# A change to a kernel

A Trainium2 kernel in raw Bass. Each change is traced through the code before it is run; then its result is given, and at the end why.

## The reference

~~~python
import numpy as np
import jax
import jax.numpy as jnp
def _softmax(x, axis=-1):
    return jax.nn.softmax(x, axis=axis)
def _gelu(x):
    return jax.nn.gelu(x, approximate=True)
def _silu(x):
    return jax.nn.silu(x)
def _sigmoid(x):
    return jax.nn.sigmoid(x)
def _layernorm(x, axis=-1, eps=1e-05):
    m = jnp.mean(x, axis=axis, keepdims=True)
    v = jnp.var(x, axis=axis, keepdims=True)
    return (x - m) / jnp.sqrt(v + eps)
def _scatter_add(tgt, idx, src, axis=0):
    return tgt.at[idx].add(src)
def _segment_sum(src, seg, n):
    return jax.ops.segment_sum(src, seg, n)
kernel_name = 'mk_rec_standalone_d1_rec_r8_12985b'
def setup_inputs(seed: int=0):
    np.random.seed(seed)
    _w = jnp.asarray
    def _rec_inputs():
        import jax
        import jax.numpy as jnp
        _rk = jax.random.key(seed)
        r_ids = jax.random.randint(jax.random.fold_in(_rk, 1), (512, 32, 20), 0, 12500, jnp.int32)
        r_lengths = jax.random.randint(jax.random.fold_in(_rk, 2), (512, 32), 0, 21, jnp.int32)
        return (r_ids, r_lengths)
    r_ids, r_lengths = _rec_inputs()
    def _L0_rec_setup():
        import jax, jax.numpy as jnp
        import numpy as np
        B, F, V, L, E = (512, 32, 12500, 20, 64)
        key = jax.random.key(seed)
        k1, k2, k3 = jax.random.split(key, 3)
        ids = jax.random.randint(k1, (B, F, L), 0, V, dtype=jnp.int64)
        lengths = jax.random.randint(k2, (B, F), 0, L + 1, dtype=jnp.int64)
        tables = jax.random.normal(k3, (F, V, E), dtype=jnp.float32) * 0.02
        return {'ids': ids, 'lengths': lengths, 'tables': tables}
    _L0_rec_all = _L0_rec_setup()
    _L0_rec_in = {k: v for k, v in _L0_rec_all.items() if k in ('tables',)}
    del _L0_rec_all
    return {'r_ids': r_ids, 'r_lengths': r_lengths, 'L0_rec_tables': _L0_rec_in['tables']}
def reference(r_ids, r_lengths, L0_rec_tables):
    import jax
    import jax.numpy as jnp
    def _L0_rec_ref(ids, lengths, tables):
        import jax, jax.numpy as jnp
        import numpy as np
        B, F, V, L, E = (512, 32, 12500, 20, 64)
        F_, V_, E_ = tables.shape
        Bq, _, L_ = ids.shape
        flat = tables.reshape(F_ * V_, E_)
        offs = jnp.arange(F_, dtype=ids.dtype)[None, :, None] * V_
        emb = flat[ids + offs]
        mask = (jnp.arange(L_) < lengths[..., None]).astype(emb.dtype)
        pooled = jnp.einsum('bfle,bfl->bfe', emb, mask)
        out = pooled.reshape(Bq, F_ * E_)
        return jnp.nan_to_num(out)
    y = _L0_rec_ref(r_ids, r_lengths, L0_rec_tables)
    return y
_drawn_inputs = setup_inputs
def setup_inputs(seed=0):
    import zlib
    import numpy as np
    out = dict(_drawn_inputs(seed))
    spreads = {}
    factors = {}
    for name, (base, spread) in spreads.items():
        noise = np.random.default_rng([zlib.crc32(name.encode()), seed]).standard_normal(out[name].shape)
        drawn = base * np.exp(spread * noise) if base else spread * noise
        out[name] = jnp.asarray(drawn.astype(out[name].dtype))
    for name, factor in factors.items():
        out[name] = (out[name] * factor).astype(out[name].dtype)
    return out
~~~

## The kernel

This version passes the check below.

~~~python
from contextlib import ExitStack
import concourse.bass as bass
from concourse import mybir
P = 128
SLOTS = 4
SKIP = 1 << 22
FMAX = 3.4028234663852886e38
ALU = mybir.AluOpType
F32 = mybir.dt.float32
I32 = mybir.dt.int32
AX_X = mybir.AxisListType.X
def build_embedding_bag(nc, ids, lengths, tables, out):
    B, F, L = ids.shape
    _, V, E = tables.shape
    BLOCKS = B // P
    TILES = BLOCKS * F
    STEPS = TILES // SLOTS
    assert B % P == 0 and F % SLOTS == 0 and F * V + SKIP < 1 << 24
    table_rows = tables.rearrange("f v e -> (f v) e")
    ids_rows = ids.rearrange("(k p) f l -> p k (f l)", p=P)
    length_rows = lengths.rearrange("(k p) f -> p k f", p=P)
    out_rows = out.rearrange("(k p) n -> k p n", p=P)
    with ExitStack() as ctx:
        def sb(name, shape, dt):
            return ctx.enter_context(nc.sbuf_tensor(name, shape, dt))
        def sem(name):
            return ctx.enter_context(nc.semaphore(name))
        id_tile = sb("id_tile", [P, BLOCKS, F * L], I32)
        len_tile = sb("len_tile", [P, BLOCKS, F], I32)
        first_row = sb("first_row", [P, F, L], I32)
        position = sb("position", [P, F, L], I32)
        masked = sb("masked", [P, F, L], I32)
        row_of = sb("row_of", [P, TILES, L], I32)
        row_now = sb("row_now", [P, SLOTS, L], I32)
        rows = sb("rows", [P, SLOTS, L * E], F32)
        pooled = sb("pooled", [P, BLOCKS, F * E], F32)
        clamped = sb("clamped", [P, F * E], F32)
        is_number = sb("is_number", [P, F * E], I32)
        result = sb("result", [P, BLOCKS, F * E], F32)
        ids_in = sem("ids_in")
        lengths_in = sem("lengths_in")
        iotas_done = sem("iotas_done")
        index_step = sem("index_step")
        buffer_ready = [sem(f"buffer_ready{s}") for s in range(SLOTS)]
        rows_in = [sem(f"rows_in{s}") for s in range(SLOTS)]
        fill_begun = sem("fill_begun")
        pooled_done = sem("pooled_done")
        clean_step = sem("clean_step")
        block_done = sem("block_done")
        stored = sem("stored")
        block = ctx.enter_context(nc.Block())
        @block.sync
        def _(sp):
            sp.dma_start(id_tile[:], ids_rows).then_inc(ids_in, 16)
            sp.dma_start(len_tile[:], length_rows).then_inc(lengths_in, 16)
            for k in range(BLOCKS):
                sp.wait_ge(block_done, k + 1)
                sp.dma_start(out_rows[k], result[:, k, :]).then_inc(stored, 16)
            sp.wait_ge(stored, 16 * BLOCKS)
        @block.gpsimd
        def _(pool):
            nc.gpsimd.iota(first_row[:], pattern=[[V, F], [0, L]], base=0, channel_multiplier=0).then_inc(iotas_done, 1)
            nc.gpsimd.iota(position[:], pattern=[[0, F], [1, L]], base=0, channel_multiplier=0).then_inc(iotas_done, 1)
            last_row = pool.to_reg(F * V - 1)
            with pool.Fori(0, STEPS) as step:
                for s in range(SLOTS):
                    pool.wait_ge(buffer_ready[s], step + 1)
                    pool.sem_inc(fill_begun, 1)
                    for l in range(L):
                        nc.gpsimd.indirect_dma_start(
                            out=rows[:, s, l * E:(l + 1) * E], out_offset=None, in_=table_rows,
                            in_offset=bass.IndirectOffsetOnAxis(ap=row_now[:, s, l:l + 1], axis=0),
                            bounds_check=last_row, oob_is_err=False).then_inc(rows_in[s], 16)
        @block.vector
        def _(dve):
            dve.wait_ge(iotas_done, 2)
            dve.wait_ge(ids_in, 16)
            dve.wait_ge(lengths_in, 16)
            n = 0
            for k in range(BLOCKS):
                idx = row_of[:, k * F:(k + 1) * F, :]
                lens = len_tile[:, k, :].unsqueeze(2).to_broadcast([P, F, L])
                nc.vector.tensor_tensor(masked[:], position[:], lens, ALU.is_ge).then_inc(index_step, 1)
                nc.vector.tensor_tensor(idx, id_tile[:, k, :].rearrange("p (f l) -> p f l", l=L), first_row[:],
                                        ALU.add).then_inc(index_step, 1)
                n += 2
                dve.wait_ge(index_step, n)
                nc.vector.scalar_tensor_tensor(out=idx, in0=masked[:], scalar=float(SKIP), in1=idx,
                                               op0=ALU.mult, op1=ALU.add).then_inc(index_step, 1)
                n += 1
                dve.wait_ge(index_step, n)
            for s in range(SLOTS):
                nc.vector.memset(rows[:, s, :], 0.0).then_inc(index_step, 1)
                n += 1
                dve.wait_ge(index_step, n)
                nc.vector.tensor_copy(row_now[:, s, :], row_of[:, s, :]).then_inc(buffer_ready[s], 1)
            def pool_tile(step, s):
                t = step * SLOTS + s
                dve.wait_ge(rows_in[s], (step + 1) * 16 * L)
                nc.vector.tensor_reduce(
                    out=pooled[:].rearrange("p k (f e) -> p (k f) e", e=E)[:, bass.ds(t, 1), :].rearrange("p a e -> p (a e)"),
                    in_=rows[:, s, :].rearrange("p (l e) -> p e l", e=E), axis=AX_X, op=ALU.add).then_inc(pooled_done, 1)
                dve.wait_ge(pooled_done, t + 1)
            with dve.Fori(0, STEPS - 1) as step:
                for s in range(SLOTS):
                    pool_tile(step, s)
                    nc.vector.memset(rows[:, s, :], 0.0).then_inc(index_step, 1)
                    dve.wait_ge(index_step, step * SLOTS + (n + s + 1))
                    nc.vector.tensor_copy(row_now[:, s, :],
                                          row_of[:, bass.ds((step + 1) * SLOTS + s, 1), :].rearrange("p a l -> p (a l)")
                                          ).then_inc(buffer_ready[s], 1)
            for s in range(SLOTS):
                pool_tile(STEPS - 1, s)
            c = 0
            for k in range(BLOCKS):
                nc.vector.memset(result[:, k, :], 0.0).then_inc(clean_step, 1)
                nc.vector.tensor_scalar(clamped[:], pooled[:, k, :], FMAX, -FMAX, ALU.min, ALU.max).then_inc(clean_step, 1)
                nc.vector.tensor_tensor(is_number[:], pooled[:, k, :], pooled[:, k, :], ALU.is_equal).then_inc(clean_step, 1)
                c += 3
                dve.wait_ge(clean_step, c)
                nc.vector.copy_predicated(result[:, k, :], is_number[:], clamped[:]).then_inc(block_done, 1)
                dve.wait_ge(block_done, k + 1)
_INS = ["r_ids", "r_lengths", "L0_rec_tables"]
def kernel(**inputs):
    import numpy as _np
    import concourse.bacc as _bacc
    from concourse import mybir as _mybir
    from concourse.bass_utils import run_bass_kernel_spmd as _run
    nc = _bacc.Bacc("TRN2", target_bir_lowering=False, num_devices=1)
    arrays, args = {}, []
    for name in _INS:
        a = _np.ascontiguousarray(inputs[name])
        arrays[f"in_{name}_dram"] = a
        args.append(nc.dram_tensor(f"in_{name}_dram", a.shape, _mybir.dt.from_np(a.dtype), kind="ExternalInput").ap())
    B, F, _ = inputs["r_ids"].shape
    E = inputs["L0_rec_tables"].shape[2]
    out = nc.dram_tensor("out_0_dram", (B, F * E), _mybir.dt.float32, kind="ExternalOutput").ap()
    build_embedding_bag(nc, *args, out)
    r = _run(nc, [arrays], core_ids=[0])
    return r.results[0]["out_0_dram"]
~~~

## The check

Each version is built for the chip and then run in the instruction-level simulator with its race detector on. The run must end, and the outputs must be finite and agree with the reference within bounds. A version can fail by a data race, a semaphore race, a deadlock, NaN or inf, wrong values, a read of memory that it has not written, or a refusal by the build. The simulator fills memory that was never written with NaN and refuses most reads of bytes that still belong to an earlier tile. The race detector takes semaphore waits and drains, with what follows from them, as order. Queue order serves between TensorE's matmuls and transposes, except in the row-tile case below; on another engine it does not order a compute instruction's write after an earlier compute instruction's read, whatever the distance. It also counts as data races, when nothing orders them, two engines on one PSUM bank and 32-partition quadrant, reads included; two matmuls from different row tiles of one tiling mode into one bank and quadrant; and two Pool instructions in which different Q7 cores both read or both write the same 16 partitions, the cores being counted from each operand's start partition. A wait on an engine's compute instruction covers its earlier compute instructions. Most reads of SBUF or PSUM bytes last written under another tensor's name are refused, padding included.

## Change 1, to the kernel above

~~~diff
--- before.py
+++ after.py
@@ -2,139 +2,441 @@
 import concourse.bass as bass
 from concourse import mybir
 P = 128
-SLOTS = 4
+M = 20
+ROUNDS = 4
+TRIO = 3
+GROUP = 2 * TRIO
+SETS = 3
+CHUNKS = 7
+PER_CHUNK = 6
+SLOTS = 3
+CLEAN = 256
+LAG = 2
 SKIP = 1 << 22
 FMAX = 3.4028234663852886e38
+MAGIC = 12582912.0
 ALU = mybir.AluOpType
+ACT = mybir.ActivationFunctionType
 F32 = mybir.dt.float32
+F16 = mybir.dt.float16
+BF16 = mybir.dt.bfloat16
 I32 = mybir.dt.int32
 AX_X = mybir.AxisListType.X
-def build_embedding_bag(nc, ids, lengths, tables, out):
+def geometry(B, V):
+    J = -(-V // P)
+    HALF = B // 2
+    return J, HALF, 1 + CHUNKS * PER_CHUNK
+def build_embedding_bag(nc, ids, lengths, tables, lookup_ids, lookup_lengths, lookup_place, ramps, fold, out):
     B, F, L = ids.shape
     _, V, E = tables.shape
+    J, HALF, GROUPS = geometry(B, V)
+    G = F - M
     BLOCKS = B // P
-    TILES = BLOCKS * F
-    STEPS = TILES // SLOTS
-    assert B % P == 0 and F % SLOTS == 0 and F * V + SKIP < 1 << 24
+    FPR = M // ROUNDS
+    PHASES = 2 * FPR
+    WIDE = J * TRIO
+    JC = J // CHUNKS
+    CE = JC * E
+    PADDED = GROUPS * GROUP
+    PIECES = G * E // CLEAN
+    assert BLOCKS == ROUNDS and M % ROUNDS == 0 and J % CHUNKS == 0 and JC % 2 == 0 and G % SLOTS == 0
+    assert PADDED >= HALF and TRIO * L <= 64 and WIDE <= 512 and HALF <= 256 and 2 * E == P
+    assert (M - 1) * V + J * P <= F * V and F * V + SKIP < 1 << 24
     table_rows = tables.rearrange("f v e -> (f v) e")
-    ids_rows = ids.rearrange("(k p) f l -> p k (f l)", p=P)
-    length_rows = lengths.rearrange("(k p) f -> p k f", p=P)
     out_rows = out.rearrange("(k p) n -> k p n", p=P)
+    half_rows = out.rearrange("(h k p) n -> h p k n", h=2, p=P)
     with ExitStack() as ctx:
         def sb(name, shape, dt):
             return ctx.enter_context(nc.sbuf_tensor(name, shape, dt))
+        def psum(name, shape, dt):
+            return ctx.enter_context(nc.psum_tensor(name, shape, dt))
         def sem(name):
             return ctx.enter_context(nc.semaphore(name))
-        id_tile = sb("id_tile", [P, BLOCKS, F * L], I32)
-        len_tile = sb("len_tile", [P, BLOCKS, F], I32)
-        first_row = sb("first_row", [P, F, L], I32)
-        position = sb("position", [P, F, L], I32)
-        masked = sb("masked", [P, F, L], I32)
-        row_of = sb("row_of", [P, TILES, L], I32)
+        counts = [sb(f"counts{h}", [P, J, PADDED], BF16) for h in range(2)]
+        table = sb("table", [P, 2, J * E], F32)
+        low = sb("low", [P, J * E], BF16)
+        onehot_p = sb("onehot_p", [P, SETS, P], BF16)
+        onehot_j = sb("onehot_j", [P, SETS, WIDE], BF16)
+        ramp = sb("ramp", [P, P + WIDE], F16)
+        place = sb("place", [P, 2], F32)
+        p_of = sb("p_of", [P, M * 2 * GROUPS], F32)
+        j_of = sb("j_of", [P, M * 2 * GROUPS], F32)
+        folder = sb("folder", [P, E], F32)
+        sums_sb = sb("sums_sb", [P, 2, HALF], F32)
+        clean = sb("clean", [P, 2, 2 * E], F32)
+        row_of = sb("row_of", [P, BLOCKS * G + SLOTS, L], I32)
         row_now = sb("row_now", [P, SLOTS, L], I32)
         rows = sb("rows", [P, SLOTS, L * E], F32)
-        pooled = sb("pooled", [P, BLOCKS, F * E], F32)
-        clamped = sb("clamped", [P, F * E], F32)
-        is_number = sb("is_number", [P, F * E], I32)
-        result = sb("result", [P, BLOCKS, F * E], F32)
-        ids_in = sem("ids_in")
-        lengths_in = sem("lengths_in")
+        gathered = sb("gathered", [P, G * E], F32)
+        gathered_clean = sb("gathered_clean", [P, G * E], F32)
+        zero = sb("zero", [P, CLEAN], F32)
+        is_nan = sb("is_nan", [P, CLEAN], I32)
+        N = M * 2 * GROUPS
+        scratch = counts[1][:].rearrange("p a b -> p (a b)").bitcast(I32)
+        at = [0]
+        def piece(n, dt=I32):
+            at[0] += n
+            v = scratch[:, at[0] - n:at[0]]
+            return v if dt == I32 else v.bitcast(dt)
+        look_id, look_len = piece(N), piece(N)
+        work_a, work_b = piece(N, F32), piece(N, F32)
+        id_tile = piece(BLOCKS * G * L).rearrange("p (k n) -> p k n", k=BLOCKS)
+        len_tile = piece(BLOCKS * G).rearrange("p (k n) -> p k n", k=BLOCKS)
+        first_row = piece(G * L).rearrange("p (f l) -> p f l", l=L)
+        position = piece(G * L).rearrange("p (f l) -> p f l", l=L)
+        masked = piece(G * L).rearrange("p (f l) -> p f l", l=L)
+        pairs = [psum(f"pairs{s}", [P, 2, 512], F32) for s in range(SETS)]
+        sums = psum("sums", [P, 2, 256], F32)
+        folded = psum("folded", [P, 2, 256], F32)
+        inputs_in = sem("inputs_in")
+        lookups_in = sem("lookups_in")
+        gather_in = sem("gather_in")
         iotas_done = sem("iotas_done")
-        index_step = sem("index_step")
+        table_in = [sem(f"table_in{c}") for c in range(CHUNKS)]
+        table_landed = sem("table_landed")
+        onehots_ready = [sem(f"onehots_ready{s}") for s in range(SETS)]
+        counted = [sem(f"counted{s}") for s in range(SETS)]
+        set_free = [sem(f"set_free{s}") for s in range(SETS)]
+        rest_done = sem("rest_done")
+        parts_ready = sem("parts_ready")
+        table_used = sem("table_used")
+        sums_done = sem("sums_done")
+        sums_saved = sem("sums_saved")
+        folded_done = sem("folded_done")
+        folded_read = sem("folded_read")
+        cleaned = sem("cleaned")
+        stored = [sem(f"stored{h}") for h in range(2)]
+        vec = sem("vec")
+        clean_step = sem("clean_step")
+        buffer_zeroed = sem("buffer_zeroed")
         buffer_ready = [sem(f"buffer_ready{s}") for s in range(SLOTS)]
+        fill_begun = sem("fill_begun")
         rows_in = [sem(f"rows_in{s}") for s in range(SLOTS)]
-        fill_begun = sem("fill_begun")
-        pooled_done = sem("pooled_done")
-        clean_step = sem("clean_step")
-        block_done = sem("block_done")
-        stored = sem("stored")
+        added = sem("added")
+        gathered_ready = sem("gathered_ready")
+        gathered_stored = sem("gathered_stored")
+        def set_of(ph, g):
+            return (ph + g) % SETS
+        def uses(rnd, ph, c, i, s):
+            per_round = sum(set_of(a, g) == s for a in range(PHASES) for g in range(GROUPS))
+            before = sum(set_of(a, g) == s for a in range(ph) for g in range(GROUPS))
+            inside = sum(set_of(ph, g) == s for g in range(1 + i))
+            return rnd * per_round + c * (PER_CHUNK // SETS) + (before + inside)
         block = ctx.enter_context(nc.Block())
         @block.sync
         def _(sp):
-            sp.dma_start(id_tile[:], ids_rows).then_inc(ids_in, 16)
-            sp.dma_start(len_tile[:], length_rows).then_inc(lengths_in, 16)
-            for k in range(BLOCKS):
-                sp.wait_ge(block_done, k + 1)
-                sp.dma_start(out_rows[k], result[:, k, :]).then_inc(stored, 16)
-            sp.wait_ge(stored, 16 * BLOCKS)
+            sp.dma_start(look_id, lookup_ids).then_inc(lookups_in, 16)
+            sp.dma_start(look_len, lookup_lengths).then_inc(lookups_in, 16)
+            sp.dma_start(ramp[:], ramps).then_inc(inputs_in, 16)
+            sp.dma_start(place[:], lookup_place).then_inc(inputs_in, 16)
+            sp.dma_start(folder[:], fold).then_inc(inputs_in, 16)
+            def load(f, c, wait=True):
+                if wait and c == CHUNKS - 1:
+                    sp.wait_ge(sums_done, 2 * f)
+                elif wait:
+                    sp.wait_ge(table_used, (f - 1) * (CHUNKS - 1) + (c + 1))
+                src = table_rows[bass.ds(f * V, J * P), :].rearrange("(p j) e -> p (j e)", j=J)
+                sp.dma_start(table[:, 0, c * CE:(c + 1) * CE], src[:, c * CE:(c + 1) * CE]).then_inc(table_in[c], 16)
+            def report(f, c):
+                sp.wait_ge(table_in[c], f * 16 + 16)
+                sp.sem_inc(table_landed, 1)
+            def store(f, h):
+                sp.wait_ge(cleaned, 2 * f + (h + 1))
+                dst = half_rows[h][:, :, bass.ds(f * E, E)]
+                sp.dma_start(dst, clean[:, h, :].rearrange("p (k e) -> p k e", e=E)).then_inc(stored[h], 16)
+            for c in range(CHUNKS):
+                load(0, c, wait=False)
+            for c in range(CHUNKS):
+                report(0, c)
+            with sp.Fori(1, M) as f:
+                for c in range(CHUNKS):
+                    load(f, c)
+                    if c:
+                        report(f, c - 1)
+                report(f, CHUNKS - 1)
+                store(f - 1, 0)
+                store(f - 1, 1)
+            store(M - 1, 0)
+            store(M - 1, 1)
+            for h in range(2):
+                sp.wait_ge(stored[h], 16 * M)
         @block.gpsimd
         def _(pool):
-            nc.gpsimd.iota(first_row[:], pattern=[[V, F], [0, L]], base=0, channel_multiplier=0).then_inc(iotas_done, 1)
-            nc.gpsimd.iota(position[:], pattern=[[0, F], [1, L]], base=0, channel_multiplier=0).then_inc(iotas_done, 1)
+            nc.gpsimd.iota(first_row, pattern=[[V, G], [0, L]], base=M * V, channel_multiplier=0).then_inc(iotas_done, 1)
+            nc.gpsimd.iota(position, pattern=[[0, G], [1, L]], base=0, channel_multiplier=0).then_inc(iotas_done, 1)
             last_row = pool.to_reg(F * V - 1)
-            with pool.Fori(0, STEPS) as step:
-                for s in range(SLOTS):
-                    pool.wait_ge(buffer_ready[s], step + 1)
+            with pool.Fori(0, ROUNDS) as rnd:
+                for t in range(G):
+                    s = t % SLOTS
+                    pool.wait_ge(buffer_ready[s], rnd * (G // SLOTS) + (t // SLOTS + 1))
                     pool.sem_inc(fill_begun, 1)
                     for l in range(L):
                         nc.gpsimd.indirect_dma_start(
                             out=rows[:, s, l * E:(l + 1) * E], out_offset=None, in_=table_rows,
                             in_offset=bass.IndirectOffsetOnAxis(ap=row_now[:, s, l:l + 1], axis=0),
                             bounds_check=last_row, oob_is_err=False).then_inc(rows_in[s], 16)
+        @block.scalar
+        def _(act):
+            ids_rows = ids[:, M:F, :].rearrange("(k p) f l -> p k (f l)", p=P)
+            len_rows = lengths[:, M:F].rearrange("(k p) f -> p k f", p=P)
+            act.dma_start(id_tile, ids_rows).then_inc(gather_in, 16)
+            act.dma_start(len_tile, len_rows).then_inc(gather_in, 16)
+            def save_counts(rnd, ph, c, i):
+                s = set_of(ph, i + 1)
+                g = PER_CHUNK * c + (i + 1)
+                act.wait_ge(counted[s], uses(rnd, ph, c, i, s) + 1)
+                dst = counts[ph % 2][:, :, bass.ds(g * GROUP, GROUP)].rearrange("p j (t b) -> p t j b", t=2)
+                src = pairs[s][:, :, 0:WIDE].rearrange("p t (j b) -> p t j b", b=TRIO)
+                nc.scalar.activation(dst, src, ACT.Copy).then_inc(set_free[s], 1)
+            def save_sums(q, h):
+                act.wait_ge(sums_done, q + 1)
+                nc.scalar.activation(sums_sb[:, h, :], sums[:, h, 0:HALF], ACT.Copy).then_inc(sums_saved, 1)
+            def store_gathered(rnd):
+                act.wait_ge(gathered_ready, rnd * PIECES + PIECES)
+                dst = out_rows[bass.ds(rnd, 1), :, M * E:F * E].rearrange("a p n -> (a p) n")
+                act.dma_start(dst, gathered_clean[:]).then_inc(gathered_stored, 16)
+            def round_(rnd, first):
+                for ph in range(PHASES):
+                    q = rnd * PHASES + ph
+                    save_counts(rnd, ph, 0, -1)
+                    if ph == 1 and not first:
+                        store_gathered(rnd - 1)
+                    with act.Fori(0, CHUNKS) as c:
+                        for i in range(PER_CHUNK - 1):
+                            save_counts(rnd, ph, c, i)
+                    if not (first and ph == 0):
+                        save_sums(q - 1, (ph - 1) % 2)
+            round_(0, True)
+            with act.Fori(1, ROUNDS) as rnd:
+                round_(rnd, False)
+            save_sums(2 * M - 1, 1)
+            store_gathered(ROUNDS - 1)
+            act.wait_ge(gathered_stored, 16 * ROUNDS)
+        @block.tensor
+        def _(pe):
+            pe.wait_ge(inputs_in, 48)
+            def count(rnd, ph, c, i):
+                s = set_of(ph, i + 1)
+                n = uses(rnd, ph, c, i, s)
+                pe.wait_ge(onehots_ready[s], n + 1)
+                if not (isinstance(n, int) and n == 0):
+                    pe.wait_ge(set_free[s], n)
+                for t in range(2):
+                    last = nc.tensor.matmul(pairs[s][:, t, 0:WIDE], onehot_p[64 * t:64 * t + 64, s, :],
+                                            onehot_j[64 * t:64 * t + 64, s, :], start=True, stop=True)
+                last.then_inc(counted[s], 1)
+            parts = table[:].bitcast(BF16).rearrange("p t (j e x) -> p t j e x", e=E, x=2)
+            def multiply(h, j0, j1, used):
+                for j in range(j0, j1):
+                    for x, part in enumerate((parts[:, 0, j, :, 1], parts[:, 1, j, :, 1],
+                                              low[:, j * E:(j + 1) * E])):
+                        n = 3 * j + x
+                        r = 64 * (n % 2)
+                        last = nc.tensor.matmul(sums[r:r + E, h, 0:HALF], part, counts[h][:, j, 0:HALF],
+                                                start=(n < 2), stop=(n >= 3 * J - 2))
+                if j1 == J:
+                    last.then_inc(sums_done, 1)
+                elif used:
+                    last.then_inc(table_used, 1)
+            def fold_sums(q, h):
+                pe.wait_ge(sums_saved, q + 1)
+                if not (isinstance(q, int) and q < 2):
+                    pe.wait_ge(cleaned, q - 1)
+                for k in range(HALF // P):
+                    last = nc.tensor.matmul(folded[:, h, k * E:(k + 1) * E], sums_sb[:, h, k * P:(k + 1) * P],
+                                            folder[:], start=True, stop=True)
+                last.then_inc(folded_done, 1)
+            def phase(rnd, ph, with_counts=True, with_products=True, with_fold=True):
+                q = rnd * PHASES + ph
+                h = (ph - 1) % 2
+                if with_counts:
+                    count(rnd, ph, 0, -1)
+                if with_products:
+                    for s in range(SETS):
+                        pe.wait_ge(set_free[s], uses(rnd, ph, 0, -2, s))
+                    if not (isinstance(q, int) and q < 3):
+                        pe.wait_ge(sums_saved, q - 2)
+                for c in range(CHUNKS):
+                    for i in range(PER_CHUNK):
+                        if with_counts:
+                            count(rnd, ph, c, i)
+                        if with_products and i % 3 == 2:
+                            if h == 0 and i == 2:
+                                pe.wait_ge(parts_ready, rnd * (FPR * CHUNKS) + ((ph - 1) // 2 * CHUNKS + c + 1))
+                            half = JC // 2
+                            j0 = c * JC + (i // 3) * half
+                            multiply(h, j0, j0 + half, used=(h == 1 and i == 5))
+                    if c == 0 and with_fold:
+                        fold_sums(q - 2, ph % 2)
+            for ph in range(PHASES):
+                phase(0, ph, with_products=ph >= 1, with_fold=ph >= 2)
+            with pe.Fori(1, ROUNDS) as rnd:
+                for ph in range(PHASES):
+                    phase(rnd, ph)
+            phase(ROUNDS, 0, with_counts=False)
+            fold_sums(2 * M - 1, 1)
         @block.vector
         def _(dve):
+            n = [0]
+            def step(ins):
+                n[0] += 1
+                ins.then_inc(vec, 1)
+                dve.wait_ge(vec, n[0])
+            nc.vector.memset(zero[:], 0.0)
+            nc.vector.memset(row_of[:, BLOCKS * G:, :], 0)
+            for s in range(SLOTS):
+                nc.vector.memset(rows[:, s, :], 0.0)
             dve.wait_ge(iotas_done, 2)
-            dve.wait_ge(ids_in, 16)
-            dve.wait_ge(lengths_in, 16)
-            n = 0
+            dve.wait_ge(gather_in, 32)
             for k in range(BLOCKS):
-                idx = row_of[:, k * F:(k + 1) * F, :]
-                lens = len_tile[:, k, :].unsqueeze(2).to_broadcast([P, F, L])
-                nc.vector.tensor_tensor(masked[:], position[:], lens, ALU.is_ge).then_inc(index_step, 1)
-                nc.vector.tensor_tensor(idx, id_tile[:, k, :].rearrange("p (f l) -> p f l", l=L), first_row[:],
-                                        ALU.add).then_inc(index_step, 1)
-                n += 2
-                dve.wait_ge(index_step, n)
-                nc.vector.scalar_tensor_tensor(out=idx, in0=masked[:], scalar=float(SKIP), in1=idx,
-                                               op0=ALU.mult, op1=ALU.add).then_inc(index_step, 1)
-                n += 1
-                dve.wait_ge(index_step, n)
-            for s in range(SLOTS):
-                nc.vector.memset(rows[:, s, :], 0.0).then_inc(index_step, 1)
-                n += 1
-                dve.wait_ge(index_step, n)
-                nc.vector.tensor_copy(row_now[:, s, :], row_of[:, s, :]).then_inc(buffer_ready[s], 1)
-            def pool_tile(step, s):
-                t = step * SLOTS + s
-                dve.wait_ge(rows_in[s], (step + 1) * 16 * L)
-                nc.vector.tensor_reduce(
-                    out=pooled[:].rearrange("p k (f e) -> p (k f) e", e=E)[:, bass.ds(t, 1), :].rearrange("p a e -> p (a e)"),
-                    in_=rows[:, s, :].rearrange("p (l e) -> p e l", e=E), axis=AX_X, op=ALU.add).then_inc(pooled_done, 1)
-                dve.wait_ge(pooled_done, t + 1)
-            with dve.Fori(0, STEPS - 1) as step:
-                for s in range(SLOTS):
-                    pool_tile(step, s)
-                    nc.vector.memset(rows[:, s, :], 0.0).then_inc(index_step, 1)
-                    dve.wait_ge(index_step, step * SLOTS + (n + s + 1))
-                    nc.vector.tensor_copy(row_now[:, s, :],
-                                          row_of[:, bass.ds((step + 1) * SLOTS + s, 1), :].rearrange("p a l -> p (a l)")
-                                          ).then_inc(buffer_ready[s], 1)
-            for s in range(SLOTS):
-                pool_tile(STEPS - 1, s)
-            c = 0
-            for k in range(BLOCKS):
-                nc.vector.memset(result[:, k, :], 0.0).then_inc(clean_step, 1)
-                nc.vector.tensor_scalar(clamped[:], pooled[:, k, :], FMAX, -FMAX, ALU.min, ALU.max).then_inc(clean_step, 1)
-                nc.vector.tensor_tensor(is_number[:], pooled[:, k, :], pooled[:, k, :], ALU.is_equal).then_inc(clean_step, 1)
-                c += 3
-                dve.wait_ge(clean_step, c)
-                nc.vector.copy_predicated(result[:, k, :], is_number[:], clamped[:]).then_inc(block_done, 1)
-                dve.wait_ge(block_done, k + 1)
-_INS = ["r_ids", "r_lengths", "L0_rec_tables"]
-def kernel(**inputs):
-    import numpy as _np
-    import concourse.bacc as _bacc
-    from concourse import mybir as _mybir
-    from concourse.bass_utils import run_bass_kernel_spmd as _run
-    nc = _bacc.Bacc("TRN2", target_bir_lowering=False, num_devices=1)
-    arrays, args = {}, []
-    for name in _INS:
-        a = _np.ascontiguousarray(inputs[name])
-        arrays[f"in_{name}_dram"] = a
-        args.append(nc.dram_tensor(f"in_{name}_dram", a.shape, _mybir.dt.from_np(a.dtype), kind="ExternalInput").ap())
-    B, F, _ = inputs["r_ids"].shape
-    E = inputs["L0_rec_tables"].shape[2]
-    out = nc.dram_tensor("out_0_dram", (B, F * E), _mybir.dt.float32, kind="ExternalOutput").ap()
+                idx = row_of[:, k * G:(k + 1) * G, :]
+                lens = len_tile[:, k, :].unsqueeze(2).to_broadcast([P, G, L])
+                nc.vector.tensor_tensor(masked, position, lens, ALU.is_ge)
+                step(nc.vector.tensor_tensor(idx, id_tile[:, k, :].rearrange("p (f l) -> p f l", l=L), first_row, ALU.add))
+                step(nc.vector.scalar_tensor_tensor(out=idx, in0=masked, scalar=float(SKIP), in1=idx,
+                                                    op0=ALU.mult, op1=ALU.add))
+                if k == 0:
+                    for s in range(SLOTS):
+                        nc.vector.tensor_copy(row_now[:, s, :], row_of[:, s, :]).then_inc(buffer_ready[s], 1)
+            dve.wait_ge(inputs_in, 48)
+            dve.wait_ge(lookups_in, 32)
+            step(nc.vector.tensor_scalar(work_a, look_id, 1.0 / J, 0.5 / J - 0.5, ALU.mult, ALU.add))
+            step(nc.vector.tensor_scalar(p_of[:], work_a, MAGIC, MAGIC, ALU.add, ALU.subtract))
+            step(nc.vector.scalar_tensor_tensor(out=work_b, in0=p_of[:], scalar=-float(J), in1=look_id,
+                                                op0=ALU.mult, op1=ALU.add))
+            step(nc.vector.tensor_scalar(work_a, work_b, float(TRIO), place[:, 1:2], ALU.mult, ALU.add))
+            step(nc.vector.scalar_tensor_tensor(out=j_of[:], in0=look_len, scalar=place[:, 0:1], in1=work_a,
+                                                op0=ALU.is_gt, op1=ALU.mult))
+            def onehots(rnd, ph, c, i):
+                s = set_of(ph, i + 1)
+                k = uses(rnd, ph, c, i, s)
+                if not (isinstance(k, int) and k == 0):
+                    dve.wait_ge(counted[s], k)
+                col = rnd * (PHASES * GROUPS) + c * PER_CHUNK + (ph * GROUPS + i + 1)
+                nc.vector.tensor_scalar(onehot_p[:, s, :], ramp[:, 0:P], p_of[:, bass.ds(col, 1)], None, ALU.is_equal)
+                nc.vector.tensor_scalar(onehot_j[:, s, :], ramp[:, P:], j_of[:, bass.ds(col, 1)], None,
+                                        ALU.is_equal).then_inc(onehots_ready[s], 1)
+            def save_counts(rnd, ph, c, i):
+                s = set_of(ph, i + 1)
+                g = PER_CHUNK * c + (i + 1)
+                dve.wait_ge(counted[s], uses(rnd, ph, c, i, s) + 1)
+                dst = counts[ph % 2][:, :, bass.ds(g * GROUP, GROUP)].rearrange("p j (t b) -> p t j b", t=2)
+                src = pairs[s][:, :, 0:WIDE].rearrange("p t (j b) -> p t j b", b=TRIO)
+                nc.vector.tensor_copy(dst, src).then_inc(set_free[s], 1)
+            high_of_table = table[:, 0, :].bitcast(BF16).rearrange("p (n x) -> p n x", x=2)[:, :, 1]
+            high_of_rest = table[:, 1, :].bitcast(BF16).rearrange("p (n x) -> p n x", x=2)[:, :, 1]
+            def cut_rest(f, c):
+                sl = bass.ds(c * CE, CE)
+                dve.wait_ge(table_landed, f * CHUNKS + c + 1)
+                nc.vector.tensor_tensor(table[:, 1, sl], table[:, 0, sl], high_of_table[:, sl],
+                                        ALU.subtract).then_inc(rest_done, 1)
+            def cut_low(f, c):
+                sl = bass.ds(c * CE, CE)
+                dve.wait_ge(rest_done, f * CHUNKS + c + 1)
+                nc.vector.tensor_tensor(low[:, sl], table[:, 1, sl], high_of_rest[:, sl],
+                                        ALU.subtract).then_inc(parts_ready, 1)
+            def cleaning(dst, src, k):
+                w = dst.shape[1]
+                nc.vector.tensor_tensor(is_nan[:, 0:w], src, src, ALU.not_equal).then_inc(clean_step, 1)
+                nc.vector.tensor_scalar(dst, src, FMAX, -FMAX, ALU.min, ALU.max).then_inc(clean_step, 1)
+                dve.wait_ge(clean_step, k * 2 + 2)
+                return nc.vector.copy_predicated(dst, is_nan[:, 0:w], zero[:, 0:w])
+            def clean_half(rnd, ph):
+                q = rnd * PHASES + (ph - 2)
+                h = ph % 2
+                dve.wait_ge(folded_done, q + 1)
+                f = rnd * FPR + (ph // 2 - 1)
+                if not (isinstance(f, int) and f == 0):
+                    dve.wait_ge(stored[h], f * 16)
+                nc.vector.tensor_copy(clean[:, h, :], folded[:, h, 0:2 * E]).then_inc(folded_read, 1)
+                dve.wait_ge(folded_read, q + 1)
+                cleaning(clean[:, h, :], clean[:, h, :], q + rnd * PIECES).then_inc(cleaned, 1)
+                dve.wait_ge(cleaned, q + 1)
+            def clean_gathered(rnd):
+                if not (isinstance(rnd, int) and rnd == 0):
+                    dve.wait_ge(gathered_stored, rnd * 16)
+                for m in range(PIECES):
+                    sl = slice(m * CLEAN, (m + 1) * CLEAN)
+                    cleaning(gathered_clean[:, sl], gathered[:, sl],
+                             rnd * (PHASES + PIECES) + (PHASES - 2 + m)).then_inc(gathered_ready, 1)
+                    dve.wait_ge(gathered_ready, rnd * PIECES + (m + 1))
+            def add_rows(rnd, t):
+                s = t % SLOTS
+                k = rnd * G + t
+                dve.wait_ge(rows_in[s], rnd * (G // SLOTS * 16 * L) + (t // SLOTS + 1) * 16 * L)
+                nc.vector.tensor_reduce(out=gathered[:, t * E:(t + 1) * E],
+                                        in_=rows[:, s, :].rearrange("p (l e) -> p e l", e=E),
+                                        axis=AX_X, op=ALU.add).then_inc(added, 1)
+                dve.wait_ge(added, k + 1)
+                nc.vector.memset(rows[:, s, :], 0.0).then_inc(buffer_zeroed, 1)
+                dve.wait_ge(buffer_zeroed, k + 1)
+                nc.vector.tensor_copy(row_now[:, s, :], row_of[:, bass.ds(k + SLOTS, 1), :].rearrange("p a l -> p (a l)")
+                                      ).then_inc(buffer_ready[s], 1)
+            def chunk(rnd, ph, c, cut):
+                f = rnd * FPR + ph // 2
+                for i in range(PER_CHUNK):
+                    onehots(rnd, ph, c, i)
+                    if cut is not None and i == 0:
+                        cut_rest(f, c + cut)
+                    if cut is not None and i == 3:
+                        cut_low(f, c + cut)
+                save_counts(rnd, ph, c, PER_CHUNK - 1)
+            def round_(rnd, first):
+                t = 0
+                for ph in range(PHASES):
+                    onehots(rnd, ph, 0, -1)
+                    for lo, hi in ((0, LAG), (LAG, CHUNKS)):
+                        cut = {(0, LAG): -LAG, (1, 0): CHUNKS - LAG}.get((ph % 2, lo))
+                        if first and ph == 0 and lo == 0:
+                            for c in range(lo, hi):
+                                chunk(rnd, ph, c, cut)
+                        else:
+                            with dve.Fori(lo, hi) as c:
+                                chunk(rnd, ph, c, cut)
+                        while t < G and t * 2 * PHASES // G <= 2 * ph + (lo > 0):
+                            add_rows(rnd, t)
+                            t += 1
+                        if lo == 0 and not (first and ph < 2):
+                            clean_half(rnd, ph)
+                clean_gathered(rnd)
+            round_(0, True)
+            with dve.Fori(1, ROUNDS) as rnd:
+                round_(rnd, False)
+            clean_half(ROUNDS, 0)
+            clean_half(ROUNDS, 1)
+def kernel(r_ids, r_lengths, L0_rec_tables):
+    import numpy as np
+    import concourse.bacc as bacc
+    from concourse.bass_utils import run_bass_kernel_spmd
+    ids, lengths, tables = (np.ascontiguousarray(a) for a in (r_ids, r_lengths, L0_rec_tables))
+    B, F, L = ids.shape
+    _, V, E = tables.shape
+    J, HALF, GROUPS = geometry(B, V)
+    def by_group(a):
+        padded = np.zeros((2, GROUPS * GROUP, M, L), a.dtype)
+        padded[:, :HALF] = a.reshape(2, HALF, M, L)
+        there = np.zeros((2, 64, M, 2, GROUPS), a.dtype)
+        there[:, :TRIO * L] = padded.reshape(2, GROUPS, 2, TRIO, M, L).transpose(2, 3, 5, 4, 0, 1).reshape(
+            2, TRIO * L, M, 2, GROUPS)
+        return there.reshape(P, M * 2 * GROUPS)
+    place = np.zeros((2, 64, 2), np.float32)
+    place[:, :, 0] = 1 << 20
+    place[:, :TRIO * L, 0] = np.arange(TRIO * L) % L
+    place[:, :TRIO * L, 1] = 1 + np.arange(TRIO * L) // L
+    ramps = np.concatenate([np.arange(P), 1 + np.arange(J * TRIO)]).astype(np.float16)
+    arrays = {
+        "ids": ids,
+        "lengths": lengths,
+        "tables": tables,
+        "lookup_ids": by_group(ids[:, :M]),
+        "lookup_lengths": by_group(np.broadcast_to(lengths[:, :M, None], (B, M, L))),
+        "lookup_place": place.reshape(P, 2),
+        "ramps": np.tile(ramps, (P, 1)),
+        "fold": np.tile(np.eye(E, dtype=np.float32), (2, 1)),
+    }
+    nc = bacc.Bacc("TRN2", target_bir_lowering=False, num_devices=1)
+    args = [nc.dram_tensor(n, a.shape, mybir.dt.from_np(a.dtype), kind="ExternalInput").ap()
+            for n, a in arrays.items()]
+    out = nc.dram_tensor("out", (B, F * E), F32, kind="ExternalOutput").ap()
     build_embedding_bag(nc, *args, out)
-    r = _run(nc, [arrays], core_ids=[0])
-    return r.results[0]["out_0_dram"]
+    return run_bass_kernel_spmd(nc, [arrays], core_ids=[0]).results[0]["out"]
~~~

### Trace

1. The diff, in order.
- Constants: J=98, HALF=256, GROUPS=43, G=12, FPR=5, PHASES=10, WIDE=294, JC=14, CE=896, PADDED=258, PIECES=3, N=1720, SLOTS=3.
- New SBUF tensors; index scratch carved out of `counts[1]`; PSUM `pairs[0..2]`, `sums`, `folded`; new semaphores; `set_of`, `uses`.
- SP: lookup loads, table chunks (`table_in`, `table_landed`), stores of `clean` (`cleaned`, `stored`).
- Pool: gathers for features 20..31, 12 tiles per round.
- ACT: `id_tile`/`len_tile` loads, `save_counts`, `save_sums`, `store_gathered`.
- PE: `count`, `multiply`, `fold_sums`.
- DVE: index setup, `onehots`, table cuts, `cleaning`, `add_rows`. The old clean block goes, with `result`, `clamped` and `block_done`.
- Host: regrouped ids, `place`, `ramps`, `fold`.

2. SBUF bytes per partition: counts 101136, table 50176, low 12544, onehot_p 768, onehot_j 1764, ramp 844, place 8, p_of and j_of 13760, folder 256, sums_sb 2048, clean 1024, row_of 4080, row_now 240, rows 15360, gathered pair 6144, zero and is_nan 2048. The total is 212200. The Trainium skill, "SBUF — State Buffer", gives about 208 KiB usable, so about 600 bytes remain before alignment. The scratch takes 4·1720+960+48+720 = 8608 words of 12642. PSUM takes 3·2+1+1 = 8 banks; both halves of `sums` share one bank, and both halves of `folded` share another.

3. Operands. `count` puts row tile t (partitions 64t..64t+63) into `pairs[s][:, t, 0:WIDE]`, a bank of its own, 294 ≤ 512 columns. `multiply` writes partitions 0..63 or 64..127; `start=(n < 2)` opens each range once, in different quadrants. Pool touches no PSUM, and no DMA does. The table read ends at row 19·12500+12544 = 250044 of 400000.

4. Setup on DVE. `zero`, `rows` and the tail of `row_of` are set with no increment, but the first `step` wait covers these earlier instructions. `masked` is rewritten for k=1 only after the `step` wait on its reader. Is the scratch overwritten early? ACT first writes `counts[1]` in phase 1, after `counted`, which follows `onehots_ready`, which follows the last `step` on `j_of`. That chain closes it.

5. Sets. Phase 0: g=0,1,2 use sets 0,1,2 with n=0. For g=3, set 0, n=1: DVE waits `counted[0] >= 1` before rewriting the one-hots, and PE waits `set_free[0] >= 1` from ACT's copy of g=0. Each chunk adds 2 uses per set, as `c * (PER_CHUNK // SETS)` says. ACT and DVE both raise `set_free[s]`, but each raise follows its own `counted[s]` value, and that matmul pair waited for the previous raise, so the increments form one chain.

6. Table ring: can it lock? For f=1, `load(1, c)` waits `table_used >= c+1`, raised in phase 2 after PE chunk c. DVE in chunk c+2 waits `table_landed >= 7+c+1`, which SP raises after issuing `load(1, c+1)`. That needs PE chunk c+1, whose one-hots DVE has already issued. Chunks 5 and 6 need `sums_done >= 2`, raised at the end of phase 2, and DVE cuts them in phase 3, chunks 0 and 1. No cycle forms. The rewrites of `table[:, 1]` and `low` follow PE's reads through `table_used` (for chunk 6, `sums_done`), the load and `table_landed`.

7. `clean_step` counts. Round 0 cleans q=0..7 with k=0..7, `clean_gathered` uses k=8,9,10, and round 1 begins with q=8, k=8+3=11. The last calls use k=38+12=50 and 51, of 40+12 = 52 cleanings. Every wait `k * 2 + 2` matches.

8. Neighbours inside `cleaning`:
`nc.vector.tensor_tensor(is_nan[:, 0:w], src, src, ALU.not_equal).then_inc(clean_step, 1)`
`nc.vector.tensor_scalar(dst, src, FMAX, -FMAX, ALU.min, ALU.max).then_inc(clean_step, 1)`
`dve.wait_ge(clean_step, k * 2 + 2)`
In `clean_gathered`, `dst` is `gathered_clean` and `src` is `gathered`, so the second instruction writes nothing the first reads. In `clean_half` the call is `cleaning(clean[:, h, :], clean[:, h, :], ...)`. Does anything order the clamp's write after the comparison's read? First call: round 0, ph=2, q=0, h=0. `dve.wait_ge(folded_read, 1)` orders the copy out of `folded` before both. Then the comparison reads `clean[:, 0, 0:128]`, raising `clean_step` to 1, and the clamp writes the same 512 bytes per partition. No wait for 1 stands between them; the only wait is for 2, after both. The check does not take queue order on VectorE as ordering a write after an earlier read. This is an unordered read and write of SBUF, on every schedule, in all 40 `clean_half` calls.

9. The shared `sums` bank. ACT runs `save_sums(q - 1, ...)` at the end of phase q. PE in phase q+1 writes the other half, and its `sums_saved >= q - 2`, taken with its own phase number, covers only product q−2. In a middle phase the first `multiply` follows `count` of g=3, which waits `set_free` for ACT's g=0 copy, issued after `save_sums`; that wait covers the earlier ACT instruction. In `phase(ROUNDS, 0, with_counts=False)` the link is gone. PE waits `sums_saved >= 38` and the `set_free` totals, all raised before `save_sums(38, 0)`. ACT reads half 0 once `sums_done` is 39, while PE writes half 1 of the same bank and quadrants; `fold_sums(38, 0)` waits for 39 only after chunk 0's matmuls. The Trainium skill, "PSUM — Partial Sum Buffer", states that disjoint columns of one bank and quadrant still collide. This is a second race, near the end.

10. The shared `folded` bank. `fold_sums(q)` runs in phase q+2, after one-hots that DVE issues after `clean_half` of q−1. At the end, `fold_sums(39, 1)` waits `cleaned >= 38`, which covers q=37, while `clean_half(ROUNDS, 0)` reads half 0 for q=38. Nothing orders these two: a third race of the same kind.

11. Gather path. Tile t=0 waits `rows_in[0] >= 320`, t=3 waits 640, and the last tile, round 3, t=11, waits 3·1280+1280 = 5120, which is 16 fills of 320. The prefetch index k+3 reaches 50, inside the 51 rows, the last three zeroed. `memset(rows...)` follows the `added` wait, and `row_now` is rewritten after `rows_in`. `gathered` is rewritten after the `gathered_ready` wait.

12. Values. The id v gives p = round(v/98 + 0.5/98 − 0.5) = floor(v/98), with a margin of 0.005; j·3 + 1..3 ≤ 294 is exact in fp16; counts ≤ 20 are exact in bf16; three bf16 parts restore the fp32 entry.

13. Weighing. Space fits with about 600 bytes spare before alignment, counts agree, and no cycle was found. The in-place `cleaning` of step 8 is met first, in phase 2 of round 0, on every schedule. The bank conflicts of steps 9 and 10 come at the end and are of the same class. A refusal by the build over the narrow SBUF margin or the register-held offsets remains possible, but no printed line shows one. The forecast is a data race on `clean`.

Verdict before the run: it fails with a data race (chance of passing: 4 in 100).

### Result

The version failed with a data race.

~~~text
PsumBankConflict: PSUM bank conflict (core 0): Activation READ(sums) and the earlier PE WRITE(sums) both use PSUM bank 6, partitions 0-31, and nothing orders them: the earlier instruction is PE instruction #15005 and engine Activation is only synchronized with PE instructions through #14982.
Prior Instruction I-11955 :  PE Matmult out=[dt.float32@sums_set+256:[[512, 64], [1, 256]]] in=[dt.bfloat16@counts1_set+1806:[[25284, 128], [1, 256]], dt.bfloat16@table_set+13441:[[25088, 128], [2, 64]]] start_tensor_calc=False stop_tensor_calc=False tile_size=(128, 64) tile_position=(0, 0) 
Current Instruction I-2000 : ACT Activation wait:S[sums_done]>=R[Activation_tmp_1997] out=[dt.float32@sums_sb_set:[[512, 128], [1, 256]]] in=[dt.float32@sums_set:[[512, 128], [1, 256]], 0, 1, 0] func=ActivationFunctionType.Copy  update:S[sums_saved]++1
~~~

## Trying a fix

Step 9 found this: PE #15005 is 23 matmuls beyond #14982, reaching `j=7` of `phase(ROUNDS, 0, with_counts=False)`, while Activation reads half 0. PE needs `sums_saved >= q - 1`. Step 10's `folded` wait has the same slip; step 8's in-place clamp needs a wait too.

~~~diff
--- before.py
+++ after.py
@@ -241,6 +241,6 @@
             def fold_sums(q, h):
                 pe.wait_ge(sums_saved, q + 1)
-                if not (isinstance(q, int) and q < 2):
-                    pe.wait_ge(cleaned, q - 1)
+                if not (isinstance(q, int) and q < 1):
+                    pe.wait_ge(cleaned, q)
                 for k in range(HALF // P):
                     last = nc.tensor.matmul(folded[:, h, k * E:(k + 1) * E], sums_sb[:, h, k * P:(k + 1) * P],
@@ -255,6 +255,6 @@
                     for s in range(SETS):
                         pe.wait_ge(set_free[s], uses(rnd, ph, 0, -2, s))
-                    if not (isinstance(q, int) and q < 3):
-                        pe.wait_ge(sums_saved, q - 2)
+                    if not (isinstance(q, int) and q < 2):
+                        pe.wait_ge(sums_saved, q - 1)
                 for c in range(CHUNKS):
                     for i in range(PER_CHUNK):
@@ -339,4 +339,5 @@
                 w = dst.shape[1]
                 nc.vector.tensor_tensor(is_nan[:, 0:w], src, src, ALU.not_equal).then_inc(clean_step, 1)
+                dve.wait_ge(clean_step, k * 2 + 1)
                 nc.vector.tensor_scalar(dst, src, FMAX, -FMAX, ALU.min, ALU.max).then_inc(clean_step, 1)
                 dve.wait_ge(clean_step, k * 2 + 2)
~~~

At the tail PE now waits for 39 saves before writing half 1 of `sums`, and for 39 cleanings before the last fold. Neither wait can lock: save 38 needs only `sums_done` 39, and cleaning 38 needs only `fold_sums(38, 0)`. The clamp waits for its comparison at count `2k + 1`, with the totals unchanged. No SBUF is added. Wrong values or another hidden ordering fault remain possible, but passing is likelier. Chance of passing: 77 in 100.

The patched version passed the check.

The run confirms that the patched version passes; it was not run on a chip. The wait on `sums_saved` cures the fault, but, standing before the counts, it also holds those of g=1 and g=2 in steady phases, which the fault does not require. The `cleaned` and clamp waits were not tested alone. The clamp "needs a wait too" is unproven: 38 calls ran unreported. "needs only `fold_sums(38, 0)`" is false: `clean_half(ROUNDS, 0)` also waits `stored[0] >= 304`.

## Why change 1 failed

By the Trainium skill, "PSUM — Partial Sum Buffer", order is owed per bank and quadrant, not per address, so a wait must cover the other half's reader too. Before the change nothing needed it: DVE reduced the rows in SBUF and the kernel used no PSUM. A chip would be harmed where the two overlap: that page gives a collision error and mostly wrong reads (not run).

The trace in hindsight. The right class was reached through a wrong first cause. Step 9 has the reported fault, with correct numbers, but the trace ranked it second. Its "all raised before `save_sums(38, 0)`" is too strong: the last `set_free` raise, from DVE's copy of g=42, is not ordered against that save. The race stands, since no raise that PE waits for there needs the save.

Step 13 is false in "The in-place `cleaning` of step 8 is met first": the run passed 38 `clean_half` calls (q=0..37) without a report and stopped on `sums`. Step 8 reads the lines rightly, since no wait separates the comparison from the clamp, but its conclusion, a race on every schedule, is not borne out by that run. The check's stated rule and the result disagree here, and the patched version, which adds a wait between the two, does not settle it; nothing is settled for the chip.

Step 10's `folded` conflict was not reached in the failing run, and the patched version orders it with `pe.wait_ge(cleaned, q)`. The build doubts, SBUF margin and register offsets, are settled: it built.

To carry over. Where two halves of a double buffer share one PSUM bank and 32-partition quadrant, check that each engine's access to one half is ordered against the other engine's access to the other half. Trace the closing phase separately when it drops work whose waits supplied that order in the steady phases.
